# A change to a kernel

A Trainium2 kernel in raw Bass. Each change is traced through the code before it is run; then its result is given, and at the end why.

## The inputs

From the reference program:

~~~python
kernel_name = 'mk_hybrid_d2_jaxref_r8_4ea434'
~~~

The reference program's inputs, by name, type and shape:

~~~text
L0_attn_a_x: float32 [2, 1024, 128]
L0_attn_a_qkv_w: float32 [384, 128]
L0_attn_a_qkv_b: float32 [384]
L0_attn_a_out_w: float32 [128, 128]
L0_attn_a_out_b: float32 [128]
L0_attn_b_W_in: float32 [256, 128]
L0_attn_b_b_in: float32 [256]
L0_attn_b_W_s: float32 [128, 128]
L0_attn_b_b_s: float32 [128]
L0_attn_b_W_o: float32 [128, 128]
L0_attn_b_b_o: float32 [128]
L0_ffn_w_gate: int32 [384, 128]
L0_ffn_w_up: int32 [384, 128]
L0_ffn_w_down: int32 [128, 384]
L1_attn_a_W_q: float32 [128, 128]
L1_attn_a_W_k: float32 [128, 128]
L1_attn_a_W_v: float32 [128, 128]
L1_attn_a_W_o: float32 [128, 128]
L1_attn_a_W_down_kv: float32 [128, 32]
L1_attn_a_W_up_k: float32 [32, 128]
L1_attn_a_W_up_v: float32 [32, 128]
L1_attn_b_in_proj_w: float32 [560, 128]
L1_attn_b_conv_w: float32 [128, 1, 4]
L1_attn_b_conv_b: float32 [128]
L1_attn_b_out_proj_w: float32 [128, 144]
L1_attn_b_ln_g: float32 [128]
L1_attn_b_ln_b: float32 [128]
L1_attn_b_gn_g: float32 [128]
L1_attn_b_gn_b: float32 [128]
L1_attn_b_A_log: float32 [128, 16]
L1_attn_b_D: float32 [128]
L1_ffn_w1_w: float32 [512, 128]
L1_ffn_w1_s: float32 [512]
L1_ffn_w2_w: float32 [512, 128]
L1_ffn_w2_s: float32 [512]
L1_ffn_h1_w: float32 [512, 512]
L1_ffn_h1_s: float32 [512]
L1_ffn_h2_w: float32 [512, 512]
L1_ffn_h2_s: float32 [512]
L1_ffn_w3_w: float32 [128, 512]
L1_ffn_w3_s: float32 [128]
~~~

## The kernel

This version passes the check below. Parts that the changes do not touch are left out, as marked.

~~~python
from contextlib import ExitStack
import numpy as np
import concourse.bass as bass
from concourse import mybir
F32 = mybir.dt.float32
BF16 = mybir.dt.bfloat16
I32 = mybir.dt.int32
U8 = mybir.dt.uint8
ALU = mybir.AluOpType
ACT = mybir.ActivationFunctionType
AX_X = mybir.AxisListType.X
P = 128
B, S = 2, 1024
TOK = B * S
CH = 512
# ... lines 16 to 31 left out
KP = 48
# ... lines 33 to 42 left out
    same = lambda w: (p[:, None] // w == p[None, :] // w).astype(f)
# ... lines 44 to 81 left out
def build(nc, W, out):
    ctx = ExitStack()
    with ctx:
# ... lines 85 to 91 left out
        PS = ctx.enter_context(nc.psum_tensor("PS", [P, 8, CH], F32))
        XP = sb("XP", [P, TOK])
        XR = sb("XR", [P, TOK])
        XN = sb("XN", [P, TOK])
        SQ = sb("SQ", [P, NCH, CH])
# ... lines 97 to 140 left out
        def place(free, dt=F32, at=None):
            size = int(np.prod(free)) * (2 if dt == BF16 else 4)
            if at is None:
                at = arena_at[0]
                arena_at[0] += size
            assert at + size <= ARENA, (at, size)
            v = arena[:, at:at + size].bitcast(dt)
# ... lines 148 to 154 left out
        def chunk(c, n=CH):
            return bass.ts(c, n)
# ... lines 157 to 174 left out
        ln_centered, ln_squared, ln_copied, ln_var = sem("ln_centered"), sem("ln_squared"), sem("ln_copied"), sem("ln_var")
        ln_log, ln_root = sem("ln_log"), sem("ln_root")
        ln_affine, ln_free = sem("ln_affine"), sem("ln_free")
# ... lines 178 to 180 left out
        def ln_pe(t, k, stage):
            src = XP if stage < 2 else XR
            for c, bank in enumerate(LN_BANKS[k]):
                if stage > 0:
                    t.wait_ge(x_ready, 2 + NCH * (stage - 1) + (c // 2 * 2 + 1 if stage == 2 else c))
                t.matmul(PS[:, bank, :], center[:], src[:, c * CH:(c + 1) * CH], start=True,
# ... lines 187 to 192 left out
        def ln_act(a, k):
            nc.scalar.preload_act_table_set(LOG_EXP)
            for c, bank in enumerate(LN_BANKS[k]):
                a.wait_ge(ln_centered, NCH * k + c + 1)
                nc.scalar.activation(SQ[:, c, :], PS[:, bank, :], ACT.Square).then_inc(ln_squared, 1)
            for c0 in (0, 2):
                for c in (c0, c0 + 1):
                    a.wait_ge(ln_var, NCH * k + c + 1)
                    nc.scalar.activation(SQ[:, c, :], PS[:, VAR_BANKS[k][c % 2], :], ACT.Ln, bias=eps[:, 2:3]
                                         ).then_inc(ln_log, 1)
                for c in (c0, c0 + 1):
                    a.wait_ge(ln_log, NCH * k + c + 1)
                    nc.scalar.activation(SQ[:, c, :], SQ[:, c, :], ACT.Exp, scale=-0.5).then_inc(ln_root, 1)
        def ln_dve(v, k):
            for c, bank in enumerate(LN_BANKS[k]):
                v.wait_ge(ln_root, NCH * k + c + 1)
                v.tensor_tensor(XN[:, c * CH:(c + 1) * CH], PS[:, bank, :], SQ[:, c, :], ALU.mult).then_inc(ln_free, 1)
# ... lines 210 to 234 left out
        def a0_qk_pe(t, c):
            if c == 0:
                t.wait_ge(ln_free, ln_count(0, 0))
            else:
                t.wait_ge(ln_free, ln_count(0, NCH - 1))
# ... lines 240 to 243 left out
            x = XN[:, c * CH:(c + 1) * CH]
            for n, bank in enumerate(a0_banks(c)):
                t.matmul(PS[:, bank, :], qkvT[:, n * P:(n + 1) * P], x, start=True, stop=True).then_inc(a0_qk, 1)
        def a0_ss_pe(t, c):
            for n, bank in enumerate(a0_banks(c)):
                t.wait_ge(a0_sq, 2 * c + n + 1)
                t.wait_ge(a0_raw, 2 * c + n + 1)
                t.matmul(PS[:, bank, :], headsum[:], QKS[:, n, :], start=True, stop=True).then_inc(a0_ss, 1)
        def a0_v_pe(t, c, part):
# ... lines 253 to 258 left out
            for w in ((0, 1, 2, 3), (4,))[part]:
                k0 = c * CH + win_start(w)
                mm = t.matmul(PS[:, a0_v_banks(c)[part], w % 4 * P:(w % 4 + 1) * P], XN[:, k0:k0 + P], qkvT[:, 2 * P:3 * P],
# ... lines 262 to 290 left out
        def a0_values_pe(t, n):
            c, w, q0, q1, m = window_of(n)
            if n == 0:
                t.wait_ge(ln_free, ln_count(0, NCH - 1))
# ... lines 295 to 334 left out
        def a0_square_act(a, c):
            for n, bank in enumerate(a0_banks(c)):
# ... lines 337 to 339 left out
                nc.scalar.activation(QKS[:, n, :], PS[:, bank, :], ACT.Square, bias=bqk[:, n:n + 1]).then_inc(a0_sq, 1)
        def a0_norm_act(a, c, part):
            b0 = a0_banks(c)[0]
            if part == 0:
# ... lines 344 to 346 left out
                nc.scalar.activation(QKL, PS[:, b0:b0 + 2, :], ACT.Ln, bias=eps[:, 0:1]).then_inc(a0_chain, 1)
                a.wait_ge(a0_chain, 4 * c + 1)
                nc.scalar.activation(QKL, QKL, ACT.Exp, scale=0.5).then_inc(a0_chain, 1)
            else:
                a.wait_ge(a0_chain, 4 * c + 2)
                nc.scalar.activation(QKL, QKL, ACT.Ln, bias=eps[:, 1:2]).then_inc(a0_chain, 1)
                a.wait_ge(a0_chain, 4 * c + 3)
                nc.scalar.activation(QKL, QKL, ACT.Exp, scale=-1.0).then_inc(a0_chain, 1)
# ... lines 355 to 362 left out
        def a0_inverse_act(a, n):
# ... lines 364 to 369 left out
            nc.scalar.activation(RD[n % 2][:, 0:m], RD[n % 2][:, 0:m], ACT.Exp, scale=-1.0).then_inc(a0_rd, 1)
# ... lines 371 to 385 left out
        def a0_raw_dve(v, c):
            for n, (raw, bank) in enumerate(zip((Q0, K0), a0_banks(c))):
# ... lines 388 to 391 left out
                v.tensor_scalar(raw[:, c % 2, :], PS[:, bank, :], bqk[:, n:n + 1], None, ALU.add).then_inc(a0_raw, 1)
        def a0_unit_dve(v, c):
            v.wait_ge(a0_chain, 4 * c + 4)
            v.wait_ge(a0_raw, 2 * c + 2)
            for n, raw in enumerate((Q0, K0)):
                v.tensor_tensor(raw[:, c % 2, :], raw[:, c % 2, :], QKL[:, n, :], ALU.mult).then_inc(a0_kn, 1)
        def a0_v_dve(v, c, part):
            v.wait_ge(a0_v, 2 * c + part + 1)
            if part == 0:
                if c >= 2:
                    v.wait_ge(a0_pv, NT0 * (c - 1))
                v.tensor_tensor(VC[c % 2][:, 0:4, :], PS[:, a0_v_banks(c)[0], :].rearrange("p (w d) -> p w d", w=4),
                                bvrow[:].rearrange("p (w d) -> p w d", w=1).broadcast_to((P, 4, P)), ALU.add
                                ).then_inc(a0_vc, 1)
            else:
                v.tensor_tensor(VC[c % 2][:, 4, :], PS[:, a0_v_banks(c)[1], 0:P], bvrow[:], ALU.add).then_inc(a0_vc, 1)
        def a0_mask_dve(v, n):
            c, w, q0, q1, m = window_of(n)
            window = windowf[:, q0:q1].rearrange("p (o q) -> p o q", o=1).broadcast_to((P, 2 * GH, q1 - q0))
            for half in range(2):
                e = queries(E0[n % 2][:, 2 * half * m:2 * (half + 1) * m], q1 - q0)
                v.wait_ge(a0_s_free, 2 * n + half + 1)
                v.tensor_tensor(e, e, window, ALU.mult).then_inc(a0_masked, 1)
        def a0_norm_dve(v, n):
# ... lines 416 to 420 left out
            v.tensor_tensor(OS[c % 2][:, :, q0:q1], queries(PS[:, PV_BANK, 0:m], q1 - q0), queries(RD[n % 2][:, 0:m], q1 - q0),
                            ALU.mult).then_inc(a0_on, 1)
        def a0_residual_dve(v, c):
            v.wait_ge(a0_y, c + 1)
            v.scalar_tensor_tensor(out=XP[:, chunk(c)], in0=PS[:, 6, :], scalar=bo0[:, 0:1], in1=XP[:, chunk(c)],
                                   op0=ALU.add, op1=ALU.add).then_inc(x_ready, 1)
        def a0_dve(v):
# ... lines 428 to 432 left out
            for j in range(GH):
                v.tensor_scalar(QZ[0][:, j, :], Q0[:, 0, :], quad[:, j:j + 1], None, ALU.mult).then_inc(a0_qz, 1)
# ... lines 435 to 450 left out
        def a0_pool(g):
            for c in range(1, NCH):
# ... lines 453 to 455 left out
                for j in range(GH):
                    nc.gpsimd.tensor_tensor(QZ[c % 2][:, j, :], Q0[:, c % 2, :], quad[:, j:j + 1].broadcast_to((P, CH)),
                                            ALU.mult).then_inc(a0_qz, 1)
# ... lines 459 to 461 left out
        def f0_pe(t, use, k):
            def up(c, j):
                t.wait_ge(ln_free, ln_count(k, 0) + c)
                for b in range(NJ0):
# ... lines 466 to 470 left out
                    x = XN[:, chunk(c)]
# ... lines 472 to 474 left out
            def down(c, j):
                t.wait_ge(f0_h_free, 2 + NJ0 * NCH * use + NJ0 * c + NJ0)
                if j == 0:
                    t.wait_ge(ln_free, ln_count(k, NCH - 1))
# ... lines 479 to 499 left out
        def f0_dve(v, use, natural):
            def up(c, j):
                for b in range(NJ0):
# ... lines 503 to 505 left out
                    v.tensor_tensor(F0_H[:, j, b, :], F0_SG[:, r, :], PS[:, 2 + r, :], ALU.mult).then_inc(f0_h_free, 1)
            def down(c, j):
                v.wait_ge(f0_y, NCH * use + c + 1)
                if natural:
                    dst = XR[:, bass.ds((c - j) * CH, S)].rearrange("p (a two) -> p a two", two=2)[:, :, j]
                    v.tensor_tensor(dst, PS[:, 4, :], XP[:, chunk(c)], ALU.add).then_inc(x_ready, 1)
                else:
                    v.tensor_tensor(XR[:, chunk(c)], PS[:, 4, :], XR[:, chunk(c)], ALU.add).then_inc(x_ready, 1)
# ... lines 514 to 525 left out
        def b0_pe(t, k):
            for c in range(NCH + 3):
                if c < NCH:
                    t.wait_ge(ln_free, ln_count(k, c if c < 2 else NCH - 1))
                    if c == 1:
                        t.wait_ge(ln_log, NCH * (k + 1))
                    x = XN[:, c * CH:(c + 1) * CH]
# ... lines 533 to 540 left out
        def b0_act(a):
            for c in range(NCH + 1):
                if c < NCH:
                    a.wait_ge(b0_gv, c + 1)
                    nc.scalar.activation(GT[:, c, :], PS[:, 2 * c, :], ACT.Sigmoid, bias=bin_[:, 0:1]).then_inc(b0_gate, 1)
                if c >= 1:
                    a.wait_ge(b0_s, c)
                    nc.scalar.activation(SV[:, c - 1, :], PS[:, 2 * c - 1, :], ACT.Tanh, bias=bs_[:, 0:1]).then_inc(b0_sv, 1)
        def b0_dve(v):
            def scan(c):
                v.wait_ge(b0_gate, c + 1)
                v.tensor_scalar(SA[:, c, :], GT[:, c, :], -1.0, 1.0, ALU.mult, ALU.add).then_inc(b0_a, 1)
                v.wait_ge(b0_sv, c + 1)
                v.tensor_tensor(SBB[:, c, :], GT[:, c, :], SV[:, c, :], ALU.mult).then_inc(b0_b, 1)
# ... lines 555 to 558 left out
                v.tensor_tensor_scan(HS[:, c, :], SA[:, c, :], SBB[:, c, :],
                                     0.0 if c % 2 == 0 else HS[:, c - 1, CH - 1:CH], ALU.mult, ALU.add).then_inc(b0_h, 1)
            def residual(c):
                x = slice(c * CH, (c + 1) * CH)
                v.wait_ge(b0_y, c + 1)
                v.scalar_tensor_tensor(out=XS[:, c, :], in0=PS[:, c, :], scalar=bo_[:, 0:1], in1=XN[:, x],
                                       op0=ALU.add, op1=ALU.add).then_inc(b0_t, 1)
                v.wait_ge(b0_t, c + 1)
                v.tensor_tensor(XR[:, x], XR[:, x], XS[:, c, :], ALU.add).then_inc(x_ready, 1)
            for c in range(NCH + 3):
                if c < NCH:
                    v.wait_ge(b0_gv, c + 1)
                    v.tensor_scalar(XV[:, c, :], PS[:, 2 * c + 1, :], bin_[:, 1:2], None, ALU.add).then_inc(b0_val, 1)
# ... lines 572 to 578 left out
        NSLOT = 4
        PK = place([NSLOT * 2, 2, 4, CH], BF16).rearrange("p (n e) f a t -> p n e f a t", e=2)
# ... lines 581 to 595 left out
        VT = XN[:].rearrange("p (t a g d) -> p t a g d", t=TOK // P, a=NG, g=GH)
        PIECE_ROWS = ((slice(0, 3), slice(4, 6), slice(3, 4)), (slice(2, 5), slice(1, 6, 4), slice(0, 1)))
        scr = nc.dram_tensor("scr", (2, B, P, KP // HD, 2, 2, CH), BF16).ap()
# ... lines 599 to 637 left out
        def a1_prep_pe(t):
            wait_loads(t, 3)
            for c in range(NCH):
                x = XN[:, c * CH:(c + 1) * CH]
                t.wait_ge(ln_free, ln_count(4, c))
# ... lines 643 to 652 left out
                t.wait_ge(ln_free, ln_count(4, NCH - 1))
# ... lines 654 to 659 left out
        def a1_prep_act(a):
            wait_loads(a, 3)
            nc.scalar.copy(negb[:], negrow[:]).then_inc(a1_neg, 1)
            nc.scalar.copy(trib[:], tri[:]).then_inc(a1_neg, 1)
            def take_kv(c):
                a.wait_ge(a1_qkv, c + 1)
                nc.scalar.copy(KV, PS[:, 1, :]).then_inc(a1_kv, 1)
            def take_latent(c):
                a.wait_ge(a1_lat, c + 1)
                nc.scalar.copy(LAT, PS[:, 2, :]).then_inc(a1_latc, 1)
            def split(c):
                if c > 1:
                    a.wait_ge(a1_stored[c % 2], STORES)
                for v in range(4):
                    a.wait_ge(a1_ver, 4 * c + v + 1)
                    nc.scalar.copy(SPL[c % 2][:, v, 0, :], V32[c % 2][:, v, :]).then_inc(a1_hi, 1)
# ... lines 676 to 678 left out
                for v in range(4):
                    a.wait_ge(a1_r1, 4 * c + v + 1)
                    nc.scalar.copy(SPL[c % 2][:, v, 1, :], V32[c % 2][:, v, :]).then_inc(a1_mid, 1)
# ... lines 682 to 685 left out
        def a1_prep_dve(v):
            v.wait_ge(a1_tab, 48)
            v.wait_ge(ln_free, ln_count(4, NCH - 1))
            with v.Fori(0, B) as b:
                for j in range(2):
                    c = b * 2 + j
                    v.wait_ge(a1_qkv, c + 1)
                    for n, tab in ((0, FALL), (1, RISE), (2, RISE), (3, FALL)):
# ... lines 694 to 696 left out
                        v.scalar_tensor_tensor(out=V32[j][:, n, :], in0=PS[:, 0 if n < 2 else 3, :],
                                               scalar=SCALE if n < 2 else 1.0, in1=tab[:, j * CH:(j + 1) * CH],
                                               op0=ALU.mult, op1=ALU.mult).then_inc(a1_ver, 1)
                    v.tensor_copy(XN[:, chunk(c)], PS[:, 4, :]).then_inc(a1_v, 1)
                    for n in range(4):
                        v.wait_ge(a1_hi, 4 * c + n + 1)
                        v.tensor_tensor(V32[j][:, n, :], V32[j][:, n, :], SPL[j][:, n, 0, :], ALU.subtract).then_inc(a1_r1, 1)
# ... lines 704 to 717 left out
        def a1_prep_pool(g):
            with g.Fori(0, NCH // 2) as i:
                for j in range(2):
                    for v in range(4):
                        g.wait_ge(a1_mid, 4 * (i * 2 + j) + v + 1)
                        nc.gpsimd.tensor_tensor(SPL[j][:, v, 2, :], V32[j][:, v, :], SPL[j][:, v, 1, :],
                                                ALU.subtract).then_inc(a1_lo_free, 1)
        def a1_pool(g):
# ... lines 726 to 734 left out
            def normalize(n):
                g.wait_ge(rec_in, 64 * (n + 1))
                nc.gpsimd.tensor_tensor(ON[:, n, :], ON[:, n, :], RB, ALU.mult).then_inc(a1_nrm, 1)
# ... lines 738 to 753 left out
        def unit_pe(t, u, half):
            m, g, q = unit_of(u)
            bank = P1_PAIRS[u % 2] + half
# ... lines 757 to 763 left out
            for v, k0, k1 in ((0, lo, min(hi, edge)), (1, max(lo, edge), hi)):
                if k0 < k1:
                    mm = t.matmul(PS[:, bank, k0 - lo:k1 - lo], packed(m, g, v, slice(q * P, (q + 1) * P), KP),
# ... lines 767 to 769 left out
        def unit_dve(v, u):
            m, g, q = unit_of(u)
            bank = P1_PAIRS[u % 2]
            v.wait_ge(p1_s, u + 1)
            at = S - P - q * P
            v.tensor_tensor_reduce(JUNK[:, u % 2, :], PS[:, bank:bank + 2, :].rearrange("p a b -> p (a b)"),
                                   STRIP[:, at:at + S], 1.0, -3.0e38, ALU.mult, ALU.max,
# ... lines 777 to 787 left out
        def maxima_dve(v, j):
# ... lines 789 to 794 left out
            v.tensor_tensor(MH[rows, j % 2, 1, :], PS[rows, D_BANK, 0:P], MH[rows, j % 2, 0, :],
                            ALU.subtract).then_inc(m_l, 1)
# ... lines 797 to 835 left out
        def scores_pe(t, T, i):
# ... lines 837 to 842 left out
            for v, at, a_, b_ in layout(T)[0]:
                mm = t.matmul(PS[:, score_bank(T, i), at:at + b_ - a_],
# ... lines 845 to 875 left out
        def diag_exp_act(a, T):
            at = layout(T)[2]
            a.wait_ge(dg_m, T // 2 + 1)
            nc.scalar.activation(PT[:, T % 2, :, at:at + P], PS[:, D_BANK, :].rearrange("p (g q) -> p g q", g=GH),
                                 ACT.Exp).then_inc(dg_free, 1)
        def half_out(a, n, hf):
            a.wait_ge(pv_free, NS * n + NKT * (hf + 1))
            nc.scalar.copy(ON[:, n, hf * CH:(hf + 1) * CH], PS[:, O_BANK, :]).then_inc(o_free, 1)
        def fix_dve(v, T):
            v.wait_ge(dg_s, T // 2 + 1)
            v.tensor_tensor(PS[:, D_BANK, :], PS[:, D_BANK, :], fixT[:], ALU.mult).then_inc(dg_fix, 1)
# ... lines 887 to 899 left out
        def last_sums_pe(t, c):
            if c == 2:
                t.wait_ge(ln_free, 1 + late_count(LN5[0], 1))
            t.wait_ge(o_free, 2 * NGRP + c - 3)
            t.matmul(PS[:, A1_SUM[c], :], denspread[:], output(c, LAST), start=True, stop=True).then_inc(a1_sum, 1)
        def last_inverse_act(a, c):
# ... lines 906 to 910 left out
            nc.scalar.activation(SQ[:, c, :], SQ[:, c, :], ACT.Exp, scale=-1.0).then_inc(a1_bc, 1)
        def last_norm_dve(v, c):
            v.wait_ge(a1_bc, c - 1)
            v.tensor_tensor(output(c, LAST), output(c, LAST), SQ[:, c, :], ALU.mult).then_inc(a1_inv, 1)
        def a1_residual_dve(v, c):
            v.wait_ge(a1_y, c + 1)
            x = XR[:, c * CH:(c + 1) * CH]
            v.tensor_tensor(x, PS[:, A1_OUT[c], :], x, ALU.add).then_inc(x_ready, 1)
# ... lines 919 to 924 left out
        def idle_pe(t, times, bank):
            for _ in range(times):
                t.matmul(PS[:, bank, 0:2 * P], ident[:], w1T[:, 0:2 * P], start=True, stop=True)
        def a1_pe(t):
# ... lines 929 to 940 left out
            for T in range(NSTEP):
# ... lines 942 to 971 left out
                if T == SIXTH_FREE:
                    t.wait_ge(ln_free, 1 + late_count(LN5[0], 1))
# ... lines 974 to 1030 left out
        def a1_dve(v):
# ... lines 1032 to 1039 left out
            for T in range(NSTEP):
# ... lines 1041 to 1060 left out
                if T == LN5_AT + 1:
                    centered_dve(v, LN5[0], 0, 6, XN)
                if T == LN5_AT + 4:
                    scale_dve(v, LN5[0], 0, XN)
# ... lines 1065 to 1069 left out
        def a1_sp(sp):
            sp.wait_ge(x_ready, 1 + NCH * 4)
            for dst, name in ((STRIP, "strip"), (FALL, "fall"), (RISE, "rise")):
                sp.dma_start(dst, W[name]).then_inc(a1_tab, 16)
            def stores(c):
                b, j = c // 2, c % 2
                for k in range(3):
                    for v in range(4):
# ... lines 1078 to 1084 left out
                        dst = scr[v // 2, b, :, rows, j, v % 2, :]
                        sp.dma_start(dst, SPL[c % 2][:, v, k:k + 1, :].broadcast_to((P, 3 - k, CH))
                                     ).then_inc(a1_stored[c % 2], 16)
            def packs(n):
                for g in (1, 0, 3, 2):
                    for side in range(2):
                        dst = PK[row0(g):row0(g) + KP, n % NSLOT, side, :, g // 2 * 2:g // 2 * 2 + 2, :].rearrange("p f v t -> p f (v t)")
                        sp.dma_start(dst, scr_heads[side, n, g]).then_inc(pk_in[n % NSLOT][g // 2], 16)
            def maxima(j):
                sp.wait_ge(m_l, j + 1)
                n, hf = divmod(j, 2)
                for half in range(2):
                    for k in range(2):
                        row = 64 * half + KP + k
                        dst = PK[row:row + 1, n % NSLOT, 0, hf, :, :].rearrange("p a (t q) -> p (a t) q", q=P)
                        sp.dma_start(dst, MH[NTH * half:NTH * half + NTH, j % 2, k, :]).then_inc(pk_m, 16)
# ... lines 1101 to 1146 left out
        HH = place([DS, CH])
        DBX, HC = place([2, CH]), place([8, CH])
        BCP = place([TOK], BF16)
        XC = place([KW - 1 + S])
        XA, DT, DU, SG = (place([TOK]) for _ in range(4))
        BR = place([CH])
        HL, AN = place([DS]), place([DS])
        STT_, MV, GS = place([B, 2 * 6]), place([B, 2]), place([B, 8])
        HN, SZ = XP, SQ[:].rearrange("p c s -> p (c s)")
        V_CW, V_CB, V_GG, V_GB, V_D, V_A = 2, 2 + KW, 3 + KW, 4 + KW, 5 + KW, 6 + KW
        m_norm = mvec[:, 0:1], mvec[:, 1:2]
        m_p, m_x, m_z, m_abs, m_sg, m_gate = (sem(f"m_{x}") for x in ("p", "x", "z", "abs", "sg", "gate"))
        m_conv, m_silu, m_exp, m_ln, m_dt = (sem(f"m_{x}") for x in ("conv", "silu", "exp", "ln", "dt"))
        m_du, m_bc, m_an, m_done, m_pad = (sem(f"m_{x}") for x in ("du", "bc", "an", "done", "pad"))
        m_bb, m_cb, m_da, m_dbx, m_st, m_hc = (sem(f"m_{x}") for x in ("bb", "cb", "da", "dbx", "st", "hc"))
        m_pair, m_hp, m_ys, m_hl, m_sy, m_y = (sem(f"m_{x}") for x in ("pair", "hp", "ys", "hl", "sy", "y"))
        m_gn, m_gt, m_gd, m_yn, m_out, m_tmp, m_xn = (sem(f"m_{x}") for x in ("gn", "gt", "gd", "yn", "out", "tmp", "xn"))
        B_BANK, C_BANK, Y_BANK, ST_BANK = 4, 5, 6, 7
        NU = DS * NCH
        F1_IN, F1_OUT, F1_LAST = ((0, 2), (1, 0)), ((1, 0), (2, 1)), (2, 1)
        F1_TICKS = 2 * NJ1 + 2 * 4 * NJ1 + 4
        LN5 = {0: 0, 1: 1}
        LN6, LN7, LN8 = {0: 2, 1: 4}, {0: 3, 1: 5}, {0: 6, 1: 7}
        def late_count(pos, j):
            return NCH * 5 + 2 * pos + j + 1
        def center_pe(t, pos, b, bank, src):
            for j in range(2):
                c = 2 * b + j
                if src is XN:
                    t.wait_ge(ln_free, 1 + late_count(pos - 1, j))
                t.matmul(PS[:, bank + j, :], center[:], src[:, chunk(c)], start=True, stop=True).then_inc(ln_centered, 1)
        def variance_pe(t, pos, b, bank):
            for j in range(2):
                t.wait_ge(ln_squared, late_count(pos, j))
                t.wait_ge(ln_copied, 2 * pos + j + 1)
                t.matmul(PS[:, bank + j, :], mean[:], SQ[:, 2 * b + j, :], start=True, stop=True).then_inc(ln_var, 1)
        def square_act(a, pos, b, bank):
            for j in range(2):
                a.wait_ge(ln_centered, late_count(pos, j))
                nc.scalar.activation(SQ[:, 2 * b + j, :], PS[:, bank + j, :], ACT.Square).then_inc(ln_squared, 1)
        def centered_dve(v, pos, b, bank, dst):
# ... lines 1188 to 1193 stand in the diff
            a.wait_ge(ln_var, late_count(pos, 1))
            nc.scalar.activation(root, PS[:, bank:bank + 2, :], ACT.Ln, bias=eps[:, 2:3]).then_inc(ln_log, 1)
            a.wait_ge(ln_log, NCH * 5 + pos + 1)
            nc.scalar.activation(root, root, ACT.Exp, scale=-0.5).then_inc(ln_root, 1)
        def scale_dve(v, pos, b, dst, affine=None):
            v.wait_ge(ln_copied, 2 * pos + 2)
            v.wait_ge(ln_root, NCH * 5 + pos + 1)
            for j in range(2):
                d, root = dst[:, chunk(2 * b + j)], SQ[:, 2 * b + j, :]
                if affine is None:
# ... lines 1204 to 1211 stand in the diff
                if k < 8:
                    j, blk = divmod(k, NJ1)
                    c, r = 2 * b + j, k % 2
                    if blk == 0:
                        t.wait_ge(ln_free, 1 + late_count((LN5[b], LN8[b])[p // 2], j))
                    if k == 0 and p == 2:
                        t.wait_ge(ln_free, 1 + late_count(LN8[0], 1))
                    if k == 1 and p > 0:
                        t.wait_ge(x_f1, 2 * p)
                    if k >= 2:
                        t.wait_ge(f1_h_free, 8 * p + k - 1)
                    x = XN[:, chunk(c)]
                    t.matmul(PS[:, 2 * r, :], w1T[:, blk * P:(blk + 1) * P], x, start=True, stop=True)
                    t.matmul(PS[:, 2 * r + 1, :], w2T[:, blk * P:(blk + 1) * P], x, start=True, stop=True).then_inc(f1_gu, 1)
                elif k < 40:
                    q, half = divmod(k - 8, 2)
                    layer, j, blk = q // 8, q % 8 // NJ1, q % NJ1
                    if half == 0:
                        if q < 4:
                            t.wait_ge(f1_h_free, 8 * p + 8)
                        else:
                            t.wait_ge(f1_g, 16 * p + q - 3)
                    for kk in (2 * half, 2 * half + 1):
                        mm = t.matmul(PS[:, blk, :], (h1T, h2T)[layer][:, kk * HID1 + blk * P:kk * HID1 + (blk + 1) * P],
                                      F1_H[F1_IN[layer][j]][:, kk, :], start=(kk == 0), stop=(kk == NJ1 - 1))
                    if half == 1:
                        mm.then_inc(f1_p, 1)
                else:
                    j, half = divmod(k - 40, 2)
                    if half == 0:
                        t.wait_ge(f1_g, 16 * p + 15 + j)
                    for kk in (2 * half, 2 * half + 1):
                        mm = t.matmul(PS[:, 2 + j, :], w3T[:, kk * P:(kk + 1) * P], F1_H[F1_LAST[j]][:, kk, :],
                                      start=(kk == 0), stop=(kk == NJ1 - 1))
                    if half == 1:
                        mm.then_inc(f1_y, 1)
        def f1_act(a, p, k0, k1):
            for k in range(k0, k1):
                if k < 8:
                    blk, r = k % NJ1, k % 2
                    a.wait_ge(f1_gu, 8 * p + k + 1)
                    if 8 * p + k >= 2:
                        a.wait_ge(f1_h_free, 8 * p + k - 1)
                    nc.scalar.activation(F1_SG[:, r, :], PS[:, 2 * r, :], ACT.Silu,
                                         scale=scl[:, S_W1 + blk:S_W1 + blk + 1]).then_inc(f1_silu, 1)
                elif k < 40 and k % 2 == 1:
# ... lines 1258 to 1261 left out
                    nc.scalar.activation(F1_H[F1_OUT[layer][j]][:, blk, :], PS[:, blk, :], ACT.Gelu,
                                         scale=scl[:, s0 + blk:s0 + blk + 1]).then_inc(f1_g, 1)
        def f1_dve(v, p, k0, k1):
            b = p % 2
            for k in range(k0, k1):
                if k < 8:
                    j, blk = divmod(k, NJ1)
                    r = k % 2
                    v.wait_ge(f1_silu, 8 * p + k + 1)
                    v.scalar_tensor_tensor(out=F1_H[2 * j][:, blk, :], in0=PS[:, 2 * r + 1, :],
                                           scalar=scl[:, S_W2 + blk:S_W2 + blk + 1], in1=F1_SG[:, r, :],
                                           op0=ALU.mult, op1=ALU.mult).then_inc(f1_h_free, 1)
                elif k in (41, 43):
                    j = (k - 41) // 2
                    x = XR[:, chunk(2 * b + j)]
                    v.wait_ge(f1_y, 2 * p + j + 1)
                    v.scalar_tensor_tensor(out=x, in0=PS[:, 2 + j, :], scalar=scl[:, S_W3:S_W3 + 1], in1=x,
                                           op0=ALU.mult, op1=ALU.add).then_inc(x_f1, 1)
        M_KINDS = (0, 2, 4, 5, 1)
        def m_project_pe(t, c, bank0):
            j = c % 2
            for i, kind in enumerate(M_KINDS):
                q = 5 * j + i
                if q == 0:
                    t.wait_ge(ln_free, 1 + late_count(LN7[c // 2], 1))
                if q == 4:
                    t.wait_ge(m_x, c + 1)
                if q == 5:
                    t.wait_ge(m_dt, c)
                if q == 6:
                    t.wait_ge(m_bc, 4 * (c - 1) + 2)
                if q == 7:
                    t.wait_ge(m_sg, c)
                if q == 8:
                    t.wait_ge(m_z, c)
                if q == 9:
                    t.wait_ge(m_x, c + 1)
                t.matmul(PS[:, bank0 + q % 4, :], minT[:, kind * P:(kind + 1) * P], HN[:, chunk(c)], start=True,
                         stop=True).then_inc(m_p, 1)
        def m_bank(c, i, bank0):
            return bank0 + (5 * (c % 2) + i) % 4
        def m_evict_act(a, c, bank0):
            j = c % 2
            if c == 0:
                a.wait_ge(m_pad, 1)
            a.wait_ge(m_p, 5 * c + 1)
# ... lines 1308 to 1324 stand in the diff
            xa = XA[:, at]
            v.wait_ge(m_x, c + 1)
            v.tensor_scalar(xa, x[0], mvec[:, V_CW:V_CW + 1], mvec[:, V_CB:V_CB + 1], ALU.mult, ALU.add).then_inc(m_conv, 1)
            for k in range(1, KW):
# ... lines 1329 to 1338 stand in the diff
            a.wait_ge(m_conv, 2 * KW * (b + 1))
            nc.scalar.activation(half_batch(XA, b), half_batch(XA, b), ACT.Silu).then_inc(m_silu, 1)
            a.wait_ge(m_z, 2 * b + 2)
            nc.scalar.activation(half_batch(SZ, b), half_batch(SZ, b), ACT.Silu).then_inc(m_silu, 1)
            nc.scalar.preload_act_table_set(LOG_EXP)
            if b == 0:
                nc.scalar.activation(AN, mvec[:, V_A:V_A + DS], ACT.Exp).then_inc(m_an, 1)
            a.wait_ge(m_abs, 2 * b + 2)
            nc.scalar.activation(half_batch(DU, b), half_batch(DU, b), ACT.Exp, scale=-1.0).then_inc(m_exp, 1)
            a.wait_ge(m_exp, b + 1)
            nc.scalar.activation(half_batch(DU, b), half_batch(DU, b), ACT.Ln, bias=1.0).then_inc(m_ln, 1)
        def m_state_gate_act(a, b):
            a.wait_ge(m_sg, 2 * b + 2)
            nc.scalar.activation(half_batch(SG, b), half_batch(SG, b), ACT.Sigmoid).then_inc(m_gate, 1)
        def m_steps_dve(v, b):
            if b == 0:
                v.wait_ge(m_an, 1)
                v.tensor_scalar(AN, AN, -1.0, None, ALU.mult).then_inc(m_an, 1)
            v.wait_ge(m_ln, b + 1)
            v.wait_ge(m_dt, 2 * b + 2)
            v.scalar_tensor_tensor(out=half_batch(DT, b), in0=half_batch(DT, b), scalar=0.0, in1=half_batch(DU, b),
                                   op0=ALU.max, op1=ALU.add).then_inc(m_du, 1)
            v.wait_ge(m_du, b + 1)
            v.wait_ge(m_silu, 2 * b + 1)
            v.tensor_tensor(half_batch(DU, b), half_batch(DT, b), half_batch(XA, b), ALU.mult).then_inc(m_done, 1)
        def inputs_pe(t, u):
            c, n = divmod(u, DS)
            if n == 0:
                t.wait_ge(m_bc, 4 * (c + 1))
            if u == 0:
                t.wait_ge(m_sg, 2)
            else:
                t.wait_ge(m_dbx, u)
            t.matmul(PS[:, B_BANK, :], trib[:, n:n + 1].broadcast_to((P, P)), BCP[:, chunk(c)], start=True,
                     stop=True).then_inc(m_bb, 1)
        def outputs_pe(t, u):
            c, n = divmod(u, DS)
            t.wait_ge(*((m_z, 2) if u == 0 else (m_hc, u)))
            t.matmul(PS[:, C_BANK, :], trib[:, DS + n:DS + n + 1].broadcast_to((P, P)), BCP[:, chunk(c)],
                     start=True, stop=True).then_inc(m_cb, 1)
        def states_pe(t, q):
            c, k = divmod(q, 4)
            t.wait_ge(m_st, 4 * q + 4)
            if k == 0:
                t.wait_ge(*((m_bc, 8) if c == 0 else (m_y, 2 * c)))
# ... lines 1384 to 1387 left out
        def sum_pe(t, q):
            c, k = divmod(q, 4)
            t.wait_ge(m_hp, q + 1)
            if k == 0:
                t.wait_ge(*((m_dt, 2) if c == 0 else (m_y, 2 * c)))
# ... lines 1393 to 1401 left out
        def decay_act(a, u0):
            for u in range(u0, u0 + 8):
# ... lines 1404 to 1411 left out
                nc.scalar.activation(HH[:, n, :], DT[:, chunk(c)], ACT.Exp, scale=AN[:, n:n + 1]).then_inc(m_da, 1)
        def drive_dve(v, u):
# ... lines 1414 to 1416 left out
            v.tensor_tensor(DBX[:, u % 2, :], DU[:, chunk(c)], PS[:, B_BANK, :], ALU.mult).then_inc(m_dbx, 1)
        def step_dve(v, u):
# ... lines 1419 to 1424 left out
            v.tensor_tensor_scan(h, h, DBX[:, u % 2, :], 0.0 if c % 2 == 0 else HL[:, n:n + 1], ALU.mult, ALU.add
# ... lines 1426 to 1432 left out
            v.tensor_tensor(HC[:, u % 8, :], h, PS[:, C_BANK, :], ALU.mult).then_inc(m_hc, 1)
# ... lines 1434 to 1437 left out
        def collect_dve(v, c):
            v.wait_ge(m_ys, 4 * (c + 1))
            v.scalar_tensor_tensor(out=XA[:, chunk(c)], in0=XA[:, chunk(c)], scalar=mvec[:, V_D:V_D + 1],
                                   in1=PS[:, Y_BANK, :], op0=ALU.mult, op1=ALU.add).then_inc(m_y, 1)
            v.wait_ge(m_sy, 4 * (c + 1))
            v.wait_ge(m_gate, c // 2 + 1)
            v.tensor_tensor(SG[:, chunk(c)], SG[:, chunk(c)], PS[:, ST_BANK, :], ALU.mult).then_inc(m_y, 1)
        def step_pool(g, u):
            q, i = divmod(u, 4)
            s = [HC[:, (4 * q + k) % 8, :] for k in range(4)]
            if i in (1, 3):
                g.wait_ge(m_hc, u + 1)
                nc.gpsimd.tensor_tensor(s[i - 1], s[i - 1], s[i], ALU.add).then_inc(m_pair, 1)
            if i == 3:
                g.wait_ge(m_pair, 2 * q + 2)
                nc.gpsimd.tensor_tensor(s[0], s[0], s[2], ALU.add).then_inc(m_hp, 1)
        def carry_pool(g, b):
            for c in (2 * b, 2 * b + 1):
                g.wait_ge(ln_free, 1 + late_count(LN6[b], c % 2))
                nc.gpsimd.tensor_tensor(XR[:, chunk(c)], XR[:, chunk(c)], XN[:, chunk(c)], ALU.add).then_inc(m_xn, 1)
        def stats_dve(v, b):
            v.wait_ge(m_y, 4 * (b + 1))
            for j in range(2):
                v.bn_stats(STT_[:, b, 6 * j:6 * j + 6], XA[:, chunk(2 * b + j)]).then_inc(m_gn, 1)
# ... lines 1462 to 1465 left out
            v.tensor_tensor(g[:, 0:1], MV[:, b, 0:1], MV[:, b, 0:1], ALU.mult).then_inc(m_gn, 1)
            v.wait_ge(m_gn, 5 * b + 4)
            v.tensor_tensor(MV[:, b, 1:2], MV[:, b, 1:2], g[:, 0:1], ALU.add).then_inc(m_gn, 1)
# ... lines 1469 to 1473 left out
        def group_var_dve(v, b):
# ... lines 1475 to 1478 left out
            v.tensor_tensor(g[:, 2:3], g[:, 0:1], g[:, 0:1], ALU.mult).then_inc(m_gd, 1)
            v.wait_ge(m_gd, 6 * b + 2)
            v.scalar_tensor_tensor(out=g[:, 3:4], in0=g[:, 1:2], scalar=EPS, in1=g[:, 2:3], op0=ALU.add,
                                   op1=ALU.subtract).then_inc(m_gd, 1)
# ... lines 1483 to 1485 left out
        def group_norm_dve(v, b):
            g = GS[:, b, :]
            v.wait_ge(m_gd, 6 * b + 4)
            v.tensor_tensor(g[:, 6:7], g[:, 4:5], mvec[:, V_GG:V_GG + 1], ALU.mult).then_inc(m_gd, 1)
            v.wait_ge(m_gd, 6 * b + 5)
            v.scalar_tensor_tensor(out=g[:, 7:8], in0=g[:, 0:1], scalar=g[:, 6:7], in1=mvec[:, V_GB:V_GB + 1],
                                   op0=ALU.mult, op1=ALU.subtract).then_inc(m_gd, 1)
            v.wait_ge(m_gd, 6 * b + 6)
            for j in range(2):
                c = 2 * b + j
                v.tensor_scalar(XA[:, chunk(c)], XA[:, chunk(c)], g[:, 6:7], g[:, 7:8], ALU.mult,
                                ALU.subtract).then_inc(m_tmp, 1)
                v.wait_ge(m_tmp, c + 1)
                v.wait_ge(m_silu, 2 * b + 2)
                v.tensor_tensor(XA[:, chunk(c)], XA[:, chunk(c)], SZ[:, chunk(c)], ALU.mult).then_inc(m_yn, 1)
        def m_out_pe(t, c):
            b, j = divmod(c, 2)
            if b == 0:
                t.wait_ge(*((m_dt, 4) if j == 0 else (m_bc, 14)))
            t.wait_ge(m_y, 2 * (c + 1) if b == 0 else 2 * NCH)
            o = PS[:, OUT_BANK[b] + j, :]
            t.matmul(o, minT[:, 3 * P:4 * P], HN[:, chunk(c)], start=True, stop=False)
            t.matmul(o, mout[:, P:2 * P], SG[:, chunk(c)], start=False, stop=False)
            t.wait_ge(m_yn, c + 1)
            t.matmul(o, mout[:, 0:P], XA[:, chunk(c)], start=False, stop=True).then_inc(m_out, 1)
        def m_residual_dve(v, c):
            b, j = divmod(c, 2)
            x = XR[:, chunk(c)]
            v.wait_ge(m_out, c + 1)
            v.wait_ge(m_xn, c + 1)
            v.tensor_tensor(x, PS[:, OUT_BANK[b] + j, :], x, ALU.add).then_inc(x_m, 1)
        BEFORE = 20
        def ticks(u):
# ... lines 1519 to 1521 left out
            k = max(u - LN8_STEP - 3, 0)
            return 2, k, k + (u >= LN8_STEP + 3)
        LN6_STEP, LN7_STEP, LN8_STEP = 24, 27, 34
        LEFT = NU - LN8_STEP - 3
        LN5_TICK = 16
        def late_pe(t):
# ... lines 1528 to 1535 left out
            t.wait_ge(ln_free, 1 + late_count(LN5[1], 1))
            center_pe(t, LN6[0], 0, 4, XR)
            f1_pe(t, 1, 2, 3)
            variance_pe(t, LN6[0], 0, 4)
            f1_pe(t, 1, 3, 5)
            f1_pe(t, 1, 5, 6)
            center_pe(t, LN7[0], 0, 6, XN)
            f1_pe(t, 1, 6, 7)
            variance_pe(t, LN7[0], 0, 6)
# ... lines 1545 to 1552 left out
            for u in range(2 * DS):
                step_pe(t, u)
                f1_pe(t, *ticks(u))
                if u == LN6_STEP:
                    t.wait_ge(x_f1, 4)
                    center_pe(t, LN6[1], 1, 0, XR)
                if u == LN6_STEP + 1:
                    variance_pe(t, LN6[1], 1, 0)
                if u == LN7_STEP:
                    center_pe(t, LN7[1], 1, 2, XN)
                if u == LN7_STEP + 1:
                    variance_pe(t, LN7[1], 1, 2)
# ... lines 1565 to 1572 left out
            for u in range(2 * DS, NU):
# ... lines 1574 to 1576 left out
                if u == LN8_STEP:
                    t.wait_ge(x_m, 2)
                    t.wait_ge(m_z, 4)
                    center_pe(t, LN8[0], 0, 0, XR)
                if u == LN8_STEP + 1:
                    variance_pe(t, LN8[0], 0, 0)
                f1_pe(t, *ticks(u))
            states_pe(t, 15)
            f1_pe(t, 2, LEFT, LEFT + 2)
            sum_pe(t, 15)
            f1_pe(t, 2, LEFT + 2, LEFT + 4)
            group_mean_pe(t, 1)
            f1_pe(t, 2, LEFT + 4, LEFT + 7)
            m_out_pe(t, 2)
            m_out_pe(t, 3)
            f1_pe(t, 2, LEFT + 7, LEFT + 8)
            t.wait_ge(x_m, 4)
            center_pe(t, LN8[1], 1, 4, XR)
            f1_pe(t, 2, LEFT + 8, LEFT + 10)
            variance_pe(t, LN8[1], 1, 4)
            f1_pe(t, 2, LEFT + 10, LEFT + 12)
            f1_pe(t, 2, LEFT + 12, F1_TICKS)
            f1_pe(t, 3, 0, F1_TICKS)
        def late_act(a):
            f1_act(a, 0, 0, LN5_TICK)
            square_act(a, LN5[1], 1, 4)
            f1_act(a, 0, LN5_TICK, LN5_TICK + 6)
            root_act(a, LN5[1], 1, 4)
            f1_act(a, 0, LN5_TICK + 6, F1_TICKS)
            f1_act(a, 1, 0, 2)
            square_act(a, LN6[0], 0, 4)
            f1_act(a, 1, 2, 4)
            root_act(a, LN6[0], 0, 4)
            f1_act(a, 1, 4, 6)
            square_act(a, LN7[0], 0, 6)
            f1_act(a, 1, 6, 8)
            root_act(a, LN7[0], 0, 6)
            f1_act(a, 1, 8, 10)
            m_evict_act(a, 0, 4)
            m_evict_act(a, 1, 4)
            m_gates_act(a, 0)
            decay_act(a, 0)
            f1_act(a, 1, 10, BEFORE)
            for u in range(2 * DS):
                if u % 8 == 1 and u + 7 < 2 * DS:
                    decay_act(a, u + 7)
                f1_act(a, *ticks(u))
                if u == 2:
# ... lines 1625 to 1636 stand in the diff
                    m_evict_act(a, 3, 0)
            m_gates_act(a, 1)
            decay_act(a, 2 * DS)
            for u in range(2 * DS, NU):
                if u % 8 == 1 and u + 7 < NU:
                    decay_act(a, u + 7)
                if u == 2 * DS + 2:
# ... lines 1644 to 1649 stand in the diff
            f1_act(a, 2, LEFT, LEFT + 8)
            square_act(a, LN8[1], 1, 4)
            f1_act(a, 2, LEFT + 8, LEFT + 10)
            root_act(a, LN8[1], 1, 4)
            f1_act(a, 2, LEFT + 10, F1_TICKS)
            f1_act(a, 3, 0, F1_TICKS)
        def late_dve(v):
            v.memset(XC[:, 0:KW - 1], 0.0).then_inc(m_pad, 1)
            f1_dve(v, 0, 0, LN5_TICK)
            centered_dve(v, LN5[1], 1, 4, XN)
            scale_dve(v, LN5[1], 1, XN)
            f1_dve(v, 0, LN5_TICK, F1_TICKS)
            f1_dve(v, 1, 0, 2)
            centered_dve(v, LN6[0], 0, 4, XN)
            f1_dve(v, 1, 2, 4)
            scale_dve(v, LN6[0], 0, XN)
            f1_dve(v, 1, 4, 6)
            centered_dve(v, LN7[0], 0, 6, HN)
            f1_dve(v, 1, 6, 8)
            scale_dve(v, LN7[0], 0, HN, m_norm)
            m_evict_dve(v, 0, 4)
            m_evict_dve(v, 1, 4)
            m_steps_dve(v, 0)
            drive_dve(v, 0)
# ... lines 1674 to 1685 stand in the diff
                    m_evict_dve(v, 2, 0)
                if u == 2 * DS - 1:
                    m_evict_dve(v, 3, 0)
            collect_dve(v, 1)
            stats_dve(v, 0)
            m_steps_dve(v, 1)
            group_var_dve(v, 0)
            drive_dve(v, 2 * DS)
            group_norm_dve(v, 0)
            for u in range(2 * DS, NU):
# ... lines 1696 to 1703 stand in the diff
            f1_dve(v, 2, LEFT - 1, LEFT + 2)
            collect_dve(v, 3)
            stats_dve(v, 1)
            f1_dve(v, 2, LEFT + 2, LEFT + 4)
            group_var_dve(v, 1)
            group_norm_dve(v, 1)
            m_residual_dve(v, 2)
            m_residual_dve(v, 3)
            f1_dve(v, 2, LEFT + 4, LEFT + 8)
            centered_dve(v, LN8[1], 1, 4, XN)
            f1_dve(v, 2, LEFT + 8, LEFT + 10)
            f1_dve(v, 2, LEFT + 10, LEFT + 12)
            scale_dve(v, LN8[1], 1, XN)
            f1_dve(v, 2, LEFT + 12, F1_TICKS)
            f1_dve(v, 3, 0, F1_TICKS)
        def late_pool(g):
# ... lines 1720 to 1725 stand in the diff
                step_pool(g, u)
            group_root_pool(g, 1)
        PRELOADS = ((a1_lo_free, 8), (a1_v, 1))
        out_done = sem("out_done")
        preload = sem("preload")
        block = ctx.enter_context(nc.Block())
        @block.sync
        def _(sp):
            sp.dma_start(XP[:], W["xT"]).then_inc(x_in, 16)
            for done, n0, n1 in load_parts:
                for t, name in loads[n0:n1]:
                    sp.dma_start(t if name in early_at else t[:], W[name]).then_inc(done, 16)
            a1_sp(sp)
            for c in range(NCH):
                sp.wait_ge(x_f1, NCH + c + 1)
                sp.dma_start(out[:, chunk(c)], XR[:, chunk(c)]).then_inc(out_done, 16)
            sp.wait_ge(out_done, 16 * NCH)
        @block.tensor
        def _(t):
            t.wait_ge(x_in, 16)
            wait_loads(t, 0)
            ln_pe(t, 0, 0)
            wait_loads(t, 1)
            t.wait_ge(consts_ready, 5)
            a0_pe(t)
            ln_pe(t, 1, 1)
            t.wait_ge(ffn0_ready, 1)
            f0_pe(t, 0, 1)
            ln_pe(t, 2, 2)
            wait_loads(t, 2)
            b0_pe(t, 2)
            ln_pe(t, 3, 3)
            f0_pe(t, 1, 3)
            ln_pe(t, 4, 4)
            a1_pe(t)
            late_pe(t)
        @block.scalar
        def _(a):
            a.wait_ge(consts_ready, 5)
            wait_loads(a, 0)
# ... lines 1766 to 1779 left out
        def _(v):
            for at, (s, n) in enumerate(((x_ready, 1), (ln_free, 1), (f0_h_free, 2)) + PRELOADS):
                v.memset(tiny[:, at:at + 1], 0.0).then_inc(s, n)
# ... lines 1783 to 1790 left out
            v.tensor_scalar(ffn0[:], ffn0i, QSCALE, None, ALU.mult).then_inc(ffn0_ready, 1)
# ... lines 1792 to 1873 left out
~~~

## The check

Each version is built for the chip and then run in the instruction-level simulator with its race detector on. The run must end, and the outputs must be finite and agree with the reference within bounds. A version can fail by a data race, a semaphore race, a deadlock, NaN or inf, wrong values, a read of memory that it has not written, or a refusal by the build. The simulator fills memory that was never written with NaN and refuses most reads of bytes that still belong to an earlier tile.

## Change 1, to the kernel above

~~~diff
--- before.py
+++ after.py
@@ -1188,6 +1188,9 @@
             for j in range(2):
                 v.wait_ge(ln_squared, late_count(pos, j))
                 v.tensor_copy(dst[:, chunk(2 * b + j)], PS[:, bank + j, :]).then_inc(ln_copied, 1)
+        def centered_act(a, pos, b, bank, dst):
+            for j in range(2):
+                nc.scalar.copy(dst[:, chunk(2 * b + j)], PS[:, bank + j, :]).then_inc(ln_copied, 1)
         def root_act(a, pos, b, bank):
             root = SQ[:, 2 * b:2 * b + 2, :]
             nc.scalar.preload_act_table_set(LOG_EXP)
@@ -1204,8 +1207,14 @@
                     v.tensor_tensor(d, d, root, ALU.mult).then_inc(ln_free, 1)
                 else:
                     v.tensor_tensor(d, d, root, ALU.mult).then_inc(ln_affine, 1)
-                    v.wait_ge(ln_affine, 2 * b + j + 1)
-                    v.tensor_scalar(d, d, affine[0], affine[1], ALU.mult, ALU.add).then_inc(ln_free, 1)
+                    if b == 0:
+                        v.wait_ge(ln_affine, 2 * b + j + 1)
+                        v.tensor_scalar(d, d, affine[0], affine[1], ALU.mult, ALU.add).then_inc(ln_free, 1)
+        def affine_act(a, b, dst, affine):
+            for j in range(2):
+                d = dst[:, chunk(2 * b + j)]
+                a.wait_ge(ln_affine, 2 * b + j + 1)
+                nc.scalar.activation(d, d, ACT.Identity, scale=affine[0], bias=affine[1]).then_inc(ln_free, 1)
         def f1_pe(t, p, k0, k1):
             b = p % 2
             for k in range(k0, k1):
@@ -1308,17 +1317,25 @@
             nc.scalar.copy(XC[:, KW - 1 + j * CH:KW - 1 + (j + 1) * CH], PS[:, m_bank(c, 0, bank0), :]).then_inc(m_x, 1)
             a.wait_ge(m_p, 5 * c + 2)
             nc.scalar.activation(DU[:, chunk(c)], PS[:, m_bank(c, 1, bank0), :], ACT.Abs).then_inc(m_abs, 1)
+            if c >= 2:
+                nc.scalar.copy(DT[:, chunk(c)], PS[:, m_bank(c, 1, bank0), :]).then_inc(m_dt, 1)
+                a.wait_ge(m_p, 5 * c + 3)
+                nc.scalar.copy(BCP[:, chunk(c)], PS[:, m_bank(c, 2, bank0), :]).then_inc(m_bc, 1)
             a.wait_ge(m_p, 5 * c + 4)
             nc.scalar.copy(SG[:, chunk(c)], PS[:, m_bank(c, 3, bank0), :]).then_inc(m_sg, 1)
             a.wait_ge(m_p, 5 * c + 5)
             nc.scalar.copy(SZ[:, chunk(c)], PS[:, m_bank(c, 4, bank0), :]).then_inc(m_z, 1)
+            if c >= 2:
+                a.wait_ge(m_bc, 4 * c + 2)
+                nc.scalar.copy(BCP[64:P, chunk(c)], BR[64:P, :]).then_inc(m_bc, 1)
         def m_evict_dve(v, c, bank0):
             j, at = c % 2, chunk(c)
-            v.wait_ge(m_abs, c + 1)
-            v.tensor_copy(DT[:, at], PS[:, m_bank(c, 1, bank0), :]).then_inc(m_dt, 1)
             bc = PS[:, m_bank(c, 2, bank0), :]
-            v.wait_ge(m_p, 5 * c + 3)
-            v.tensor_copy(BCP[:, at], bc).then_inc(m_bc, 1)
+            if c < 2:
+                v.wait_ge(m_abs, c + 1)
+                v.tensor_copy(DT[:, at], PS[:, m_bank(c, 1, bank0), :]).then_inc(m_dt, 1)
+                v.wait_ge(m_p, 5 * c + 3)
+                v.tensor_copy(BCP[:, at], bc).then_inc(m_bc, 1)
             v.wait_ge(m_bc, 4 * c + 1)
             v.tensor_tensor(BR, bc, BCP[:, at], ALU.subtract).then_inc(m_bc, 1)
             x = [XC[:, k + j * CH:k + (j + 1) * CH] for k in range(KW)]
@@ -1329,10 +1346,15 @@
                 v.wait_ge(m_conv, KW * c + k)
                 v.scalar_tensor_tensor(out=xa, in0=x[k], scalar=mvec[:, V_CW + k:V_CW + k + 1], in1=xa,
                                        op0=ALU.mult, op1=ALU.add).then_inc(m_conv, 1)
-            v.wait_ge(m_bc, 4 * c + 2)
-            v.tensor_copy(BCP[64:P, at], BR[64:P, :]).then_inc(m_bc, 1)
-            v.wait_ge(m_bc, 4 * c + 3)
-            v.tensor_tensor(BCP[96:P, at], BR[96:P, :], BCP[96:P, at], ALU.subtract).then_inc(m_bc, 1)
+            if c < 2:
+                v.wait_ge(m_bc, 4 * c + 2)
+                v.tensor_copy(BCP[64:P, at], BR[64:P, :]).then_inc(m_bc, 1)
+                v.wait_ge(m_bc, 4 * c + 3)
+                v.tensor_tensor(BCP[96:P, at], BR[96:P, :], BCP[96:P, at], ALU.subtract).then_inc(m_bc, 1)
+        def third_piece_pool(g, c):
+            at = chunk(c)
+            g.wait_ge(m_bc, 4 * c + 3)
+            nc.gpsimd.tensor_tensor(BCP[96:P, at], BR[96:P, :], BCP[96:P, at], ALU.subtract).then_inc(m_bc, 1)
         def half_batch(x, b):
             return x[:, b * S:(b + 1) * S]
         def m_gates_act(a, b):
@@ -1625,12 +1647,16 @@
                     m_state_gate_act(a, 0)
                 if u == LN6_STEP:
                     square_act(a, LN6[1], 1, 0)
+                    centered_act(a, LN6[1], 1, 0, XN)
                 if u == LN6_STEP + 1:
                     root_act(a, LN6[1], 1, 0)
                 if u == LN7_STEP + 1:
                     root_act(a, LN7[1], 1, 2)
+                if u == LN7_STEP + 2:
+                    affine_act(a, 1, HN, m_norm)
                 if u == LN7_STEP:
                     square_act(a, LN7[1], 1, 2)
+                    centered_act(a, LN7[1], 1, 2, HN)
                 if u == 2 * DS - 2:
                     m_evict_act(a, 2, 0)
                 if u == 2 * DS - 1:
@@ -1644,6 +1670,7 @@
                     m_state_gate_act(a, 1)
                 if u == LN8_STEP:
                     square_act(a, LN8[0], 0, 0)
+                    centered_act(a, LN8[0], 0, 0, XN)
                 if u == LN8_STEP + 1:
                     root_act(a, LN8[0], 0, 0)
                 f1_act(a, *ticks(u))
@@ -1674,12 +1701,8 @@
             for u in range(2 * DS):
                 step_dve(v, u)
                 f1_dve(v, *ticks(u))
-                if u == LN6_STEP:
-                    centered_dve(v, LN6[1], 1, 0, XN)
                 if u == LN6_STEP + 2:
                     scale_dve(v, LN6[1], 1, XN)
-                if u == LN7_STEP:
-                    centered_dve(v, LN7[1], 1, 2, HN)
                 if u == LN7_STEP + 2:
                     scale_dve(v, LN7[1], 1, HN, m_norm)
                 if u == 2 * DS - 2:
@@ -1696,8 +1719,6 @@
                 step_dve(v, u)
                 if u in (2 * DS, 2 * DS + 1):
                     m_residual_dve(v, u - 2 * DS)
-                if u == LN8_STEP:
-                    centered_dve(v, LN8[0], 0, 0, XN)
                 if u == LN8_STEP + 2:
                     scale_dve(v, LN8[0], 0, XN)
                 f1_dve(v, *ticks(u - 1))
@@ -1720,6 +1741,10 @@
             carry_pool(g, 0)
             for u in range(2 * DS):
                 step_pool(g, u)
+            g.wait_ge(m_hp, 8)
+            third_piece_pool(g, 2)
+            third_piece_pool(g, 3)
+            g.wait_ge(m_bc, 16)
             carry_pool(g, 1)
             group_root_pool(g, 0)
             for u in range(2 * DS, NU):
~~~

### Trace

1. Hunks in order.
   - `centered_act`: ACT copies PS[bank+j] to `dst` and increments `ln_copied`.
   - `scale_dve`/`affine_act`: for b=1 the affine moves to ACT (`ln_affine`, `ln_free`, HN).
   - `m_evict_act`: for c=2,3 it adds the DT copy (`m_dt`), the BCP copy (`m_bc`), and the BCP[64:P] copy from BR (`m_bc`).
   - `m_evict_dve`: those parts stay only for c<2. BR and the convolution stay for all c.
   - `third_piece_pool`: Pool subtracts on BCP[96:P] and increments `m_bc`.
   - `late_act` and `late_dve`: centering of LN6[1], LN7[1] and LN8[0] moves to ACT, with `affine_act` at u=29.
   - `late_pool`: `m_hp`>=8, both third pieces, then `m_bc`>=16, all before `carry_pool(g, 1)`.

2. `centered_act` has no wait of its own. Does it read PSUM too early? `square_act` precedes it on ACT and waits `ln_centered` for j=0 and j=1, so both banks are full. The dropped `ln_squared` wait separated DVE from ACT on one bank; both accesses are now on ACT, whose queue the Trainium skill's PSUM page calls strict FIFO. `variance_pe` overwrites the bank only after `ln_squared` and `ln_copied` 2*pos+j+1. Closed.

3. `ln_copied` changes engine: positions 0 to 3 on DVE, 4 to 6 on ACT, 7 on DVE. Position 4 needs 9 and 10. PE waited for 7 and 8 in the position-3 variance before centering position 4, so ACT's increments come after DVE's. Position 7 is centered after PE's position-6 variance, which waited for 13 and 14. Destinations: XN chunks 2,3 at LN6[1] follow `x_f1`>=4, and PE's earlier reads precede its centering. XN chunks 0,1 at LN8[0] follow `x_m`>=2, behind `m_xn`, so Pool's carry has read them. No fault here.

4. `affine_act`: DVE multiplies and raises `ln_affine` to 3 and 4 (b=0 gave 1 and 2). ACT waits 3, then 4, and updates the same HN chunk. Scale and bias are [P,1] columns of mvec, which ACTIVATE takes. `ln_free` for position 5 comes from ACT after DVE's position-4 increments, through `ln_affine`. At u=29 ACT has already issued the copies (u=27) and the root (u=28) that DVE's scale waits for, so no cycle arises. Closed.

5. DT: c=2 waits `m_p`>=12 before Abs, then copies the same bank on ACT. `m_dt` goes 2 to 3 to 4. PE's q=5 waits 3, covering bank0+1; `m_out_pe` waits 4. Both remaining reads of that bank are on ACT, so removing DVE's `m_abs` wait leaves no collision.

6. Evict c=2, with `m_bc` at 8. ACT waits `m_p`>=13 and copies to BCP: 9. DVE waits 9, writes BR: 10. ACT waits 10, writes BCP[64:P]: 11. Pool waits 11, subtracts in place: 12. Pool's operands all start at partition 96 in SBUF, legal for GpSimd. PE's q=6 for c=3 waits 10, after both readers of that bank.

7. Is there a deadlock? ACT's evict(2) at u=30 waits for BR(2), which DVE issues after `step_dve(30)`. Decays through u=31 were issued at u=17. Pool's third piece waits `m_hp`>=8, needing `step_dve(31)`, which precedes `m_evict_dve(3)`. Then 13 releases BR(3), giving 14, ACT gives 15 and Pool 16. The printed waits form no cycle.

8. Evict c=3. ACT waits `m_p`>=18 and copies to BCP chunk 3, incrementing `m_bc`. Is Pool's c=2 increment ordered before that? `m_p` 18 is q=7 of `m_project_pe(3)`, behind `m_dt`>=3, `m_bc`>=10 and `m_sg`>=3. None involves Pool. Pool sits behind `m_hp`>=8, so the value after 11 may come from ACT's chunk-3 copy instead of Pool's chunk-2 subtract.

9. Which waits feel this? DVE's `v.wait_ge(m_bc, 4 * c + 1)` at 13 needs 11 plus both increments, so the BR overwrite cannot pass Pool's BR read. ACT's 14, Pool's 15 and `m_out_pe`'s 14 also need all their predecessors. `inputs_pe(32)` has `t.wait_ge(m_bc, 4 * (c + 1))` = 12 and reads all of BCP chunk 2. From 11, ACT's chunk-3 copy alone meets 12, with rows 96 to 127 not yet subtracted by Pool. Before the change one DVE queue made all four increments, so 12 meant chunk 2 was complete.

10. Can earlier PE waits close it? `m_out_pe(1)` waits 14, but `m_out_pe(0)` waits `m_yn`, produced by `group_norm_dve(0)`, which DVE issues after `drive_dve(v, 2 * DS)`. That drive reads the B bank filled by `inputs_pe(32)`, so `m_out_pe` cannot stand before it. `m_dbx`>=32 comes from the drive for u=31, before BR(3). Two positions would close it: after a wait on `stats_dve(0)`'s results, which follow DVE's wait at 13, or before `m_project_pe(3)`. The lines placing `inputs_pe(32)` are left out.

11. Pool's final `m_bc`>=16 protects only its own later work. `inputs_pe` at c=3 waits 16, the full total, so chunk 3 is complete there.

12. Weighing: the LN moves, the affine, bank reuse and progress all close. What remains is `m_bc`, raised by ACT for chunk 3 and by Pool for chunk 2 with no printed order between them, and a wait at 12 that either can satisfy. The data race on BCP[96:P] is its consequence. On the printed lines a semaphore race is the likeliest first failure; the unprinted position of `inputs_pe(32)` leaves substantial room for a pass.

Verdict before the run: it fails with a semaphore race (chance of passing: 45 in 100).

### Result

The version passed the check. It also gave the right result on a Trainium2 chip.

## Why change 1 passed

A near version failed with a data race:

~~~text
RaceCondition: Serialization hazard (Pool instruction with Q7 core 6 reading SBUF partitions 96-111 then Pool instruction with Q7 core 0 reading SBUF partitions 96-111): the earlier instruction is Pool instruction #80 and engine Pool is only synchronized with Pool instructions through #79 when the current instruction issues; two Q7 cores both reading, or both writing, the same 16 SBUF partitions at the same time can corrupt data and hang the Pool engine (seen on trn2 hardware). Make the Pool engine wait for the earlier instruction's completion before it issues the current one.
Earlier instruction:
[cut]
~~~

From that version to this one:

~~~diff
--- before.py
+++ after.py
@@ -1742,6 +1742,8 @@
             for u in range(2 * DS):
                 step_pool(g, u)
+            g.wait_ge(m_hp, 8)
             third_piece_pool(g, 2)
             third_piece_pool(g, 3)
+            g.wait_ge(m_bc, 16)
             carry_pool(g, 1)
             group_root_pool(g, 0)
~~~

The easiest place to break is Pool's own queue, in `late_pool`. `step_pool` and `carry_pool` use operands on all 128 partitions, so Q7 core 6 serves partitions 96 to 111. `third_piece_pool` works on `BCP[96:P, at]` and `BR[96:P, :]`. Its cores are counted from start partition 96, so core 0 serves 96 to 111.

The near version lacked both added waits. Its message names core 6, then core 0, on partitions 96-111, with Pool synchronized only through #79 when #80 is the earlier instruction. #80 is likely the final `step_pool` add, which raises `m_hp`. `third_piece_pool`'s own wait, `g.wait_ge(m_bc, 4 * c + 3)`, is met by ACT and DVE work for chunk 2 and says nothing about that add.

`g.wait_ge(m_hp, 8)` closes it: 32 units give 8 groups of four, one `m_hp` each, and every final add follows `g.wait_ge(m_pair, 2 * q + 2)`. On the other side, `g.wait_ge(m_bc, 16)` (four increments for each of four chunks) completes both third pieces before `carry_pool(g, 1)` returns to 128 partitions.

The deciding rule is the message's. The Trainium skill's GPSIMD page agrees that consecutive Pool instructions are no barrier between cores.

The trace in hindsight. Step 6 closed the new Pool operand with "Pool's operands all start at partition 96 in SBUF, legal for GpSimd", and never asked which cores those are beside the 128-partition adds. Step 7 used `m_hp`>=8 only in a deadlock check, and step 11 said that `m_bc`>=16 "protects only its own later work" without saying against what. The printed `g.wait_ge(m_hp, 8)` and `g.wait_ge(m_bc, 16)`, on Pool's own results, showed the risk and its closing.

Steps 8 to 10 found that ACT's chunk-3 copy could meet the wait of 12 in `inputs_pe`, and step 12 made that the forecast although step 10 had named placements that close it. The check reported no such race, so the passing version does not show that fault. An earlier PE wait likely orders it, for instance one on `stats_dve(0)`, which follows DVE's wait for 13. The recounted values in steps 2 to 9 hold.

To carry over. When work with operands starting at another partition is moved to Pool, check that Pool waits for completion of its own earlier instruction before it, and of the moved one before the next wide one, because the Q7 cores that serve the same partitions change. A wait met by other engines' increments does not do this unless those increments themselves are ordered after that Pool instruction's completion.
